# Mamba cross-attention block followed by a routed and shared mixture of experts

A Trainium2 kernel in raw Bass, and a series of changes to it. Each change is traced through the code, then its result is given.

`mamba_inputs` carries 32 tiles (4 batches of 8 channel tiles) through a software pipeline in which `steps` gives every engine the same turns and `on_tile` runs each stage a fixed lag behind. TensorE does the projections into PSUM, ScalarE the activations, VectorE the gate statistics and the convolution, GpSimd the step sizes, and the sync queue loads and stores. `selective_scan` then runs the state recurrence for 16 states per tile, with VectorE scanning and TensorE summing the products in PSUM. `shared_pass` routes the tokens, applies the shared expert with weights split into a head and a rest, and gathers the routed outputs; `experts` computes the routed experts. Many buffers are rings of two or four slots, and explicit semaphores, most of which count tiles, steps or loads, order producers, readers and overwriters.

## The inputs

The reference program's inputs, by name, type and shape:

~~~text
x: float32 [4, 1024, 1024]
ctx_1024: float32 [4, 1024, 512]
g_xattn: float32 [1]
g_ffn: float32 [1]
L0_xattn_in_proj_w: float32 [1024, 512]
L0_xattn_conv_w: float32 [1024, 4]
L0_xattn_conv_b: float32 [1024]
L0_xattn_x_proj_w: float32 [64, 1024]
L0_xattn_dt_proj_w: float32 [1024, 32]
L0_xattn_dt_proj_b: float32 [1024]
L0_xattn_A_log: float32 [1024, 16]
L0_xattn_D: float32 [1024]
L0_ffn_gate_w: float32 [32, 1024]
L0_ffn_gate_bias: float32 [32]
L0_ffn_w1: float32 [32, 1024, 512]
L0_ffn_w2: float32 [32, 512, 1024]
L0_ffn_w3: float32 [32, 1024, 512]
L0_ffn_shared_gate: float32 [1024, 1024]
L0_ffn_shared_up: float32 [1024, 1024]
L0_ffn_shared_down: float32 [1024, 1024]
~~~

## The kernel

This version passes the check below. Parts that the changes do not touch are left out, as marked.

~~~python
from contextlib import ExitStack
import concourse.bass as bass
from concourse import mybir
P = 128
B, L, DM = 4, 1024, 512
DI, NST, DR, DC = 1024, 16, 32, 4
H, F, FS = 1024, 512, 1024
NE, TOPK, NG, TG = 32, 4, 4, 2
CAP = 2 * (2 * 512 * TOPK // NE)
NT = B * L
SCALE, EPS = 2.0, 1e-5
ET = DI // P
KD = DM // P
KH = H // P
TT = NT // P
ST = NE * CAP // P
TPE = CAP // P
HB = 512
NEWTON = 3
ROOT = 3 + 3 * NEWTON
CHOICE = 21
ROUTE = CHOICE + 5
DROPPED = 1 << 16
ALU = mybir.AluOpType
ACT = mybir.ActivationFunctionType
# ... lines 26 to 29 left out
AX = mybir.AxisListType.X
def after(eng, sem, value):
    if isinstance(value, int):
        if value > 0:
            eng.wait_ge(sem, value)
    else:
        assert value.min_val > 0
        eng.wait_ge(sem, value)
# ... lines 38 to 44 left out
class Semaphores(list):
# ... lines 46 to 51 left out
    def __call__(self, name):
        self.append(self.nc.alloc_semaphore(name))
        return self[-1]
# ... lines 55 to 57 left out
    def start(self, turn):
        self.turn, self.n = turn, 0
# ... lines 60 to 63 left out
    def then(self, ins, gate=None):
        ins.then_inc(self.sem, 1)
        self.n += 1
        self.eng.wait_ge(self.sem, self.turn * self.per + self.n)
        if gate is not None:
            self.eng.sem_inc(gate, 1)
# ... lines 70 to 77 left out
def mamba_inputs(nc, io, dr):
    with ExitStack() as ctx:
        sb = lambda name, shape, dt=F32: ctx.enter_context(nc.sbuf_tensor(name, shape, dt))
        sem = Semaphores(nc, ctx)
        DT, LOG, SR = ET + 2, ET + 4, 4
# ... lines 83 to 103 left out
        psX = [ctx.enter_context(nc.psum_tensor(f"psX{i}", [P, L], F32)) for i in range(2)]
        psT = ctx.enter_context(nc.psum_tensor("psT", [P, L], F32))
        psD = ctx.enter_context(nc.psum_tensor("psD", [DR + 2 * NST, L], F32))
# ... lines 107 to 130 left out
        s_szst = [sem(f"p1_gate_stored{i}") for i in range(2)]
        s_ch = sem("p1_dve_steps")
        s_gate = sem("p1_dve_gate")
        s_a = sem("p1_a")
        s_a2 = sem("p1_a2")
        s_ast = sem("p1_a_stored")
        s_low = sem("p1_rounded_away")
        block = ctx.enter_context(nc.Block())
        def behind(b, et, lag):
            b, et = b + (et - lag) // ET, (et - lag) % ET
            if isinstance(b, int) and not 0 <= b < B:
                return None
            return b, et, b * ET + et
        def steps(eng, body):
            def batch(b):
                for et in range(ET):
                    body(b, et)
            batch(0)
            batch(1)
            with eng.Fori(2, B) as b:
                batch(b)
            batch(B)
            batch(B + 1)
        def on_tile(b, et, lag, do):
            tile = behind(b, et, lag)
            if tile is not None:
                do(*tile)
        def u_at(b, et, start=0, size=L):
            return u[:, bass.ds(((b % 2) * ET + et) * L + start, size)]
        @block.sync
        def _(sp):
            sp.dma_start(w_in[:], io["w_in"].rearrange("(k p) e -> p k e", p=P)).then_inc(s_w2, 16)
            def load_ctx(b):
                after(sp, s_psx, (b - 1) * ET)
                sp.dma_start(ctxT[:, bass.ds((b % 2) * KD * L, KD * L)].rearrange("p (k l) -> p k l", k=KD),
                             io["ctxT"][b].rearrange("(k p) l -> p k l", p=P)).then_inc(s_ctx, 16)
            load_ctx(0)
            for dst, src in ((w_x[:], io["w_x"].rearrange("(t p) k -> p t k", p=P)), (w_dt[:], io["w_dt"]),
                             (conv_w[:], io["conv_w"].rearrange("(t p) k -> p t k", p=P)),
                             (conv_b[:], io["conv_b"]), (dt_b[:], io["dt_b"]),
                             (a_neg[:], io["a_log_d"].rearrange("(t p) k -> p t k", p=P))):
                sp.dma_start(dst, src).then_inc(s_w, 16)
            def load_x(b, et, q):
                after(sp, s_szst[et % 2], (b * (ET // 2) + et // 2) * 16)
                sp.dma_start(xz[:, et % 2, :], io["x"][b, et * P:(et + 1) * P, :]).then_inc(s_xz[et % 2], 16)
            def store_gate(b, et, q):
                sp.wait_ge(s_sz, q + 1)
                sp.dma_start(dr["sz"][q], xz[:, et % 2, :]).then_inc(s_szst[et % 2], 16)
            def store_u(b, et, q):
                sp.wait_ge(s_u, q + 1)
                sp.dma_start(dr["u"][q], u_at(b, et)).then_inc(s_ust[et], 16)
            def store_bc(b):
                sp.wait_ge(s_xd, b + 1)
                for c in range(2):
                    sp.dma_start(dr["bc"][b, :, c, :], xd[DR + c * NST:DR + (c + 1) * NST, :]).then_inc(s_xdst, 16)
            def store_steps(b, et, q):
                sp.wait_ge(s_dl, q + 1)
                sp.dma_start(dr["dl"][q], rbuf[:, et % SR, :]).then_inc(s_st[et % SR], 16)
                sp.wait_ge(s_du, q + 1)
                sp.dma_start(dr["du"][q], ebuf[:, et % SR, :]).then_inc(s_st[et % SR], 16)
            def step(b, et):
                if et == 0 and not (isinstance(b, int) and not 0 < b < B):
# ... lines 193 to 206 left out
            for s in s_st:
                sp.wait_ge(s, 32 * B * ET // SR)
            for s in s_szst:
                sp.wait_ge(s, 16 * B * ET // 2)
        @block.tensor
        def _(pe):
            pe.wait_ge(s_w2, 16)
            def in_proj(b, et, q):
                if et == 0:
                    pe.wait_ge(s_ctx, b * 16 + 16)
                after(pe, s_pad, q - 1)
                for hb in range(2):
                    for k in range(KD):
                        mm = pe.matmul(psX[et % 2][:, hb * HB:(hb + 1) * HB], w_in[:, k, et * P:(et + 1) * P],
                                       ctxT[:, bass.ds((b % 2) * KD * L + k * L + hb * HB, HB)],
                                       start=(k == 0), stop=(k == KD - 1))
                mm.then_inc(s_psx, 1)
            def dt_proj(b, et, q):
                if et == 0:
                    pe.wait_ge(s_xd, b + 1)
                after(pe, s_abs, q)
                for hb in range(2):
                    mm = pe.matmul(psT[:, hb * HB:(hb + 1) * HB], w_dt[:, et * P:(et + 1) * P],
                                   xd[0:DR, hb * HB:(hb + 1) * HB], start=True, stop=True)
                mm.then_inc(s_dt, 1)
            def x_proj(b, et, q):
                pe.wait_ge(s_u, q + 1)
                if et == 0:
                    after(pe, s_xd, b)
                for hb in range(2):
                    mm = pe.matmul(psD[:, hb * HB:(hb + 1) * HB], w_x[:, et, :], u_at(b, et, hb * HB, HB),
                                   start=(et == 0), stop=(et == ET - 1))
                mm.then_inc(s_xp, 1)
            def step(b, et):
                on_tile(b, et, 0, in_proj)
                if isinstance(b, int) and b == 0 and et == 1:
                    pe.wait_ge(s_w, 16 * 6)
                on_tile(b, et, DT, dt_proj)
                on_tile(b, et, 2, x_proj)
            steps(pe, step)
        @block.scalar
        def _(act):
            act.wait_ge(s_w, 16 * 6)
            act.activation(a_neg[:, :, 0:NST], a_neg[:, :, 0:NST], ACT.Exp).then_inc(s_a, 1)
            act.wait_ge(s_pad0, 1)
            def low_rank(b):
                act.wait_ge(s_xp, b * ET + ET)
                after(act, s_xdst, b * 32)
                act.activation(xd[:, :], psD[:, :], ACT.Copy).then_inc(s_xd, 1)
            def u_silu(b, et, q):
                act.wait_ge(s_conv, q + 1)
                after(act, s_ust[et], b * 16)
                after(act, s_du, q - 2 * ET + 2)
                act.activation(u_at(b, et), conv[:, et % 2, :], ACT.Silu).then_inc(s_u, 1)
            def z_silu(b, et, q):
                act.wait_ge(s_z, q + 1)
                act.activation(xz[:, et % 2, :], xz[:, et % 2, :], ACT.Silu, bias=rstd[:, et % 2, 1:2],
                               scale=rstd[:, et % 2, 0:1]).then_inc(s_sz, 1)
            def pad(b, et, q):
                act.wait_ge(s_psx, q + 1)
                after(act, s_conv, q - 1)
                after(act, s_u, q - 1)
                act.activation(conv[:, et % 2, :], psX[et % 2][:, :], ACT.Identity, bias=conv_b[:, et:et + 1],
                               scale=conv_w[:, et, DC - 1:DC])
                act.activation(xpad[:, et % 2, DC - 1:DC - 1 + L], psX[et % 2][:, :], ACT.Copy).then_inc(s_pad, 1)
            def softplus(b, et, q):
                act.wait_ge(s_dt, q + 1)
                after(act, s_st[et % SR], (b * (ET // SR) + et // SR) * 32)
                act.activation(rbuf[:, et % SR, :], psT[:, :], ACT.Relu, bias=dt_b[:, et:et + 1])
                act.activation(ebuf[:, et % SR, :], psT[:, :], ACT.Abs, bias=dt_b[:, et:et + 1]).then_inc(s_abs, 1)
                if et % 2:
                    act.wait_ge(s_abs, q + 1)
                    for e in (et - 1, et):
                        act.activation(ebuf[:, e % SR, :], ebuf[:, e % SR, :], ACT.Exp, scale=-1.0).then_inc(s_exp, 1)
                    act.wait_ge(s_exp, q + 1)
                    after(act, s_dl, q - SR + 1)
                    for e in (et - 1, et):
                        act.activation(lbuf[:, e % SR, :], ebuf[:, e % SR, :], ACT.Ln, bias=1.0).then_inc(s_ln, 1)
            def step(b, et):
                if et == 2 and not (isinstance(b, int) and not 0 < b <= B):
                    low_rank(b - 1)
                on_tile(b, et, 0, pad)
                on_tile(b, et, 1, u_silu)
                on_tile(b, et, 0, z_silu)
                on_tile(b, et, DT, softplus)
            steps(act, step)
        @block.vector
        def _(dve):
            dve.memset(xpad[:, :, 0:DC - 1], 0.0).then_inc(s_pad0, 1)
            st = Steps(dve, s_ch, DC + ROOT)
            def gate_stats(b, et, q):
                st.start(q)
                dve.wait_ge(s_xz[et % 2], (b * (ET // 2) + et // 2) * 16 + 16)
                dve.bn_stats(stats[:, 0:6], xz[:, et % 2, 0:HB])
                st.then(dve.bn_stats(stats[:, 6:12], xz[:, et % 2, HB:L]), s_gate)
                st.then(dve.bn_aggr(mv[:, :], stats[:, :]))
                after(dve, s_sz, q - 1)
                inverse_root(st, dve, rstd[:, et % 2, 0:1], mv[:, 1:2], root)
                dve.scalar_tensor_tensor(out=rstd[:, et % 2, 1:2], in0=mv[:, 0:1], scalar=-1.0,
                                         in1=rstd[:, et % 2, 0:1], op0=ALU.mult, op1=ALU.mult).then_inc(s_z, 1)
            def convolve(b, et, q):
                dve.wait_ge(s_pad, q + 1)
                c = conv[:, et % 2, :]
                for k in range(DC - 1):
                    tap = dve.scalar_tensor_tensor(out=c, in0=xpad[:, et % 2, k:k + L], scalar=conv_w[:, et, k:k + 1],
                                                   in1=c, op0=ALU.mult, op1=ALU.add)
                    if k < DC - 2:
                        st.then(tap)
                    else:
                        tap.then_inc(s_conv, 1)
                st.end()
            def correction(b, et, q):
                dve.wait_ge(s_exp, q + 1)
                after(dve, s_lc, q - 1)
                dve.tensor_scalar(cbuf[:, et % 2, :], ebuf[:, et % SR, :], 1.0, 1.0, ALU.add, ALU.subtract)\
                    .then_inc(s_cor, 1)
            def step(b, et):
                on_tile(b, et, 0, gate_stats)
                if isinstance(b, int) and b == 0 and et == 0:
                    dve.wait_ge(s_a, 1)
                    dve.tensor_scalar(a_neg[:, :, 0:NST], a_neg[:, :, 0:NST], -1.0, None, ALU.mult).then_inc(s_a2, 1)
                on_tile(b, et, LOG, correction)
                on_tile(b, et, 0, convolve)
            steps(dve, step)
        @block.gpsimd
        def _(pool):
            def delta(b, et, q):
                e = et % SR
                pool.wait_ge(s_cor, q + 1)
                pool.tensor_tensor(cbuf[:, et % 2, :], ebuf[:, e, :], cbuf[:, et % 2, :], ALU.subtract).then_inc(s_low, 1)
                pool.wait_ge(s_low, q + 1)
                pool.wait_ge(s_ln, q + 1)
                pool.tensor_tensor(lbuf[:, e, :], lbuf[:, e, :], cbuf[:, et % 2, :], ALU.add).then_inc(s_lc, 1)
                pool.wait_ge(s_lc, q + 1)
                pool.tensor_tensor(rbuf[:, e, :], rbuf[:, e, :], lbuf[:, e, :], ALU.add).then_inc(s_dl, 1)
                pool.wait_ge(s_dl, q + 1)
                pool.tensor_tensor(ebuf[:, e, :], rbuf[:, e, :], u_at(b, et), ALU.mult).then_inc(s_du, 1)
            steps(pool, lambda b, et: on_tile(b, et, LOG, delta))
def selective_scan(nc, io, dr):
    with ExitStack() as ctx:
        sb = lambda name, shape, dt=F32: ctx.enter_context(nc.sbuf_tensor(name, shape, dt))
        sem = Semaphores(nc, ctx)
        NU = B * ET
        HR, IR = 4, 4
        HALF = ET // 2
        GATED, SPREAD, COPIED, SKIPPED = 1, (3, 6), 10, 10
# ... lines 353 to 367 left out
        da = [ctx.enter_context(nc.psum_tensor(f"da{i}", [P, L], F32)) for i in range(2)]
        psy = ctx.enter_context(nc.psum_tensor("psy", [P, L], F32))
        pst = ctx.enter_context(nc.psum_tensor("pst", [P, ET, P], F32))
# ... lines 371 to 389 left out
        def _(sp):
# ... lines 391 to 393 left out
                sp.dma_start(ad[:, par, :], dr["a"][i % ET]).then_inc(s_ld[par], 16)
            def load_bc(b, n):
                sp.dma_start(bc[:, n], dr["bc"][b, n].partition_broadcast(P)).then_inc(s_bc[n], 16)
            def store(i, b, et):
                sp.wait_ge(s_x1, i + 1)
                sp.dma_start(dr["x1"][b].rearrange("(t p) (e c) -> e p t c", p=P, c=P)[et], xo[:]).then_inc(s_xst, 16)
            sp.dma_start(ident[:], io["ident"]).then_inc(s_c, 16)
            sp.dma_start(gate[:], io["g_x"].partition_broadcast(P)).then_inc(s_c, 16)
            load_steps(0, 0)
            for n in range(NST):
                load_bc(0, n)
                if n == NST // 2:
                    sp.dma_start(ut[:], dr["u"][0]).then_inc(s_ut, 16)
            def batch(b):
# ... lines 408 to 429 left out
                            load_bc(b + 1, n)
            turns(sp, B, batch, last=True)
            store(NU - 1, B - 1, ET - 1)
            sp.wait_ge(s_xst, 16 * NU)
        @block.scalar
        def _(act):
            act.wait_ge(s_c, 32)
            act.activation(gate[:], gate[:], ACT.Tanh).then_inc(s_gate, 1)
            def copy_out(i):
                act.wait_ge(s_tr, 2 * i + 2)
                after(act, s_xst, i * 16)
                act.activation(xo[:], pst[:], ACT.Copy).then_inc(s_x1, 1)
            def pair(j):
                for par in range(2):
                    i = j * 2 + par
                    first = isinstance(j, int) and i == 0
                    act.wait_ge(s_ld[par], j * 48 + 48)
                    for n in range(NST):
                        after(act, s_scan, i * NST + n - 1)
                        act.activation(da[n % 2][:, :], dl[:, par, :], ACT.Exp, scale=ad[:, par, n:n + 1]).then_inc(s_da, 1)
                        if n == 2:
                            if not first:
                                act.wait_ge(s_ys, (i - 1) * NST + SKIPPED + 2)
                            act.activation(skip[:], ident[:], ACT.Copy, scale=ad[:, par, NST:NST + 1]).then_inc(s_skip, 1)
                        if n == COPIED and not first:
                            copy_out(i - 1)
            turns(act, NU // 2, pair)
            copy_out(NU - 1)
        @block.gpsimd
        def _(pool):
            def pair(j):
                for par in range(2):
                    i = j * 2 + par
                    pool.wait_ge(s_ld[par], j * 48 + 48)
                    for n in range(NST):
                        pool.wait_ge(s_bc[n], (j // (ET // 2)) * 16 + 16)
                        after(pool, s_scan, i * NST + n - IR + 1)
                        pool.tensor_tensor(dbu[:, n % IR, :], du[:, par, :], bc[:, n, 0, :], ALU.mult).then_inc(s_dbu, 1)
            turns(pool, NU // 2, pair)
        @block.vector
        def _(dve):
            def times_c(i, n):
                dve.wait_ge(s_scan, i * NST + n + 1)
                after(dve, s_ys, i * NST + n - 1)
                dve.tensor_tensor(hc[:, n % 2, :], h[:, n % HR, :], bc[:, n, 1, :], ALU.mult).then_inc(s_hc, 1)
            def gate_unit(i):
                dve.wait_ge(s_szl, i * 16 + 16)
                dve.wait_ge(s_ys, i * NST + NST)
                after(dve, s_tr, 2 * i)
                dve.scalar_tensor_tensor(out=yt[:, :], in0=psy[:, :], scalar=gate[:, 0:1], in1=sz[:],
                                         op0=ALU.mult, op1=ALU.mult).then_inc(s_gated, 1)
            def pair(j):
                for par in range(2):
                    i = j * 2 + par
                    first = isinstance(j, int) and i == 0
                    for n in range(NST):
                        dve.wait_ge(s_da, i * NST + n + 1)
                        dve.wait_ge(s_dbu, i * NST + n + 1)
                        after(dve, s_hc, i * NST + n - HR + 1)
                        dve.tensor_tensor_scan(h[:, n % HR, :], da[n % 2][:, :], dbu[:, n % IR, :], 0.0, ALU.mult,
                                               ALU.add).then_inc(s_scan, 1)
                        if n:
                            times_c(i, n - 1)
                        elif not first:
                            times_c(i - 1, NST - 1)
                        if n == GATED and not first:
                            gate_unit(i - 1)
            dve.wait_ge(s_gate, 1)
            turns(dve, NU // 2, pair)
            times_c(NU - 1, NST - 1)
            gate_unit(NU - 1)
        @block.tensor
        def _(pe):
            pe.wait_ge(s_c, 32)
            def spread(i, half):
                if half == 0:
                    pe.wait_ge(s_gated, i + 1)
                    pe.wait_ge(s_xl, i * 16 + 16)
                    after(pe, s_x1, i)
                for t in range(half * HALF, (half + 1) * HALF):
                    pe.matmul(pst[:, t, :], yt[:, t * P:(t + 1) * P], ident[:], start=True, stop=False)
                    mm = pe.matmul(pst[:, t, :], ident[:], xl[:, t, :], start=False, stop=True)
                mm.then_inc(s_tr, 1)
            def pair(j):
                for par in range(2):
                    i = j * 2 + par
                    first = isinstance(j, int) and i == 0
                    for n in range(NST):
                        if n == 0:
                            after(pe, s_gated, i)
                        pe.wait_ge(s_hc, i * NST + n + 1)
                        for hb in range(2):
                            mm = pe.matmul(psy[:, hb * HB:(hb + 1) * HB], ident[:], hc[:, n % 2, hb * HB:(hb + 1) * HB],
                                           start=(n == 0), stop=(n == NST - 1))
                        mm.then_inc(s_ys, 1)
                        if n in SPREAD and not first:
                            spread(i - 1, SPREAD.index(n))
                        if n == SKIPPED:
                            pe.wait_ge(s_skip, i + 1)
                            pe.wait_ge(s_ut, i * 16 + 16)
                            for hb in range(2):
                                pe.matmul(psy[:, hb * HB:(hb + 1) * HB], skip[:], ut[:, hb * HB:(hb + 1) * HB],
                                          start=False, stop=False)
            turns(pe, NU // 2, pair)
            spread(NU - 1, 0)
            spread(NU - 1, 1)
def shared_pass(nc, io, dr, part, slots, weights, out=None):
    route = part == 0
    with ExitStack() as ctx:
        nm = lambda name: f"{name}_s{part}"
        sb = lambda name, shape, dt=F32: ctx.enter_context(nc.sbuf_tensor(nm(name), shape, dt))
        ps = lambda name, shape: ctx.enter_context(nc.psum_tensor(nm(name), shape, F32))
        named = Semaphores(nc, ctx)
        sem = lambda name: named(nm(name))
        EG = NE // NG
        KF = HB // P
        WN = KH * HB
# ... lines 547 to 580 left out
            si = sb("si", [P, 2, TOPK], I32)
        else:
            x1t = sb("x1t", [P, 2, H])
            y = raw[:].rearrange("p r (k h) -> p r k h", h=H)
            si = sb("si", [P, 2, TOPK], I32)
        SUMS = TOPK + 1
        NC = 8 if route else 2
        s_c = sem("constants")
        s_raw = [sem(f"matrix_loaded{i}") for i in range(2)]
        s_whi, s_wlo = sem("matrix_heads"), sem("matrix_rests")
        s_tanh = sem("gate_tanh")
        s_x = [sem(f"x_loaded{i}") for i in range(2)]
        s_acl = [sem(f"acc_loaded{i}") for i in range(2)]
        s_xnst = [sem(f"xn_stored{i}") for i in range(2)]
        s_acst = [sem(f"acc_stored{i}") for i in range(2)]
# ... lines 596 to 617 left out
        def split(j, par):
            t = j * 2 + par
            i = isinstance(t, int)
            return t, i and t == 0, i and t < 2, i and t == TT - 1
        @block.sync
        def _(sp):
            consts = [(ident[:], io["ident"]), (gate[:], io["g_f"].partition_broadcast(P))]
            if route:
                consts += [(tri[:], io["tri"]), (iota[:], io["iota"].partition_broadcast(P)),
                           (lower[:].rearrange("p a b -> p (a b)"), io["lower"].partition_broadcast(P)),
                           (bias[:], io["gate_b"].partition_broadcast(P)), (tok[:], io["tok"]),
                           (gw[:], io["gate_w"].rearrange("(k p) e -> p k e", p=P))]
            for dst, src in consts:
                sp.dma_start(dst, src).then_inc(s_c, 16)
            def load(t, par):
                sp.dma_start(xt[:, par, :], x1[t] if route else xnd[t]).then_inc(s_x[par], 16)
            def store(t, par):
                sp.wait_ge(*((s_ac, t + 1) if route else (s_sum, t * SUMS + SUMS)))
                sp.dma_start(dr["acc"][t] if route else o[t], ac[:, par, :]).then_inc(s_acst[par], 16)
            load(0, 0)
            cols = slice(part * HB, (part + 1) * HB)
            for m, src in enumerate((io["w_sg"][:, cols], io["w_su"][:, cols], io["w_sd"][cols, :])):
                if m == 2:
                    sp.wait_ge(s_wlo, 1)
                sp.dma_start(raw[:, m % 2, :].rearrange("p (k f) -> p k f", k=KF if m == 2 else KH),
                             src.rearrange("(k p) f -> p k f", p=P)).then_inc(s_raw[m % 2], 16)
            if route:
                sp.wait_ge(s_init, 1)
                sp.dma_start(dr["tab"].rearrange("(p s) o -> p (s o)", p=P), zero[:]).then_inc(s_tab, 16)
            def pair(j):
                for par in range(2):
                    t, first, early, last = split(j, par)
# ... lines 650 to 666 left out
        if route:
            @block.gpsimd
            def _(pool):
                pool.memset(ones[:], 1.0)
                pool.memset(run[:], 0.0)
                pool.memset(step[:], 2 * P)
                pool.memset(zero[:], 0).then_inc(s_init, 1)
                pool.wait_ge(s_tab, 16)
                pool.wait_ge(s_c, 16 * NC)
                def pair(j):
                    for par in range(2):
                        t, first, early, last = split(j, par)
                        if not (isinstance(j, int) and j == 0):
                            pool.wait_ge(s_sct[par], j * 16 * TOPK)
                            pool.tensor_tensor(tok[:, par:par + 1], tok[:, par:par + 1], step[:], ALU.add).then_inc(s_tok, 1)
                            pool.wait_ge(s_tok, t - 1)
                        pool.wait_ge(s_slot, t + 1)
                        pool.sem_inc(s_carry, 1)
                        for k in range(TOPK):
                            pool.indirect_dma_start(dr["tab"], bass.IndirectOffsetOnAxis(ap=si[:, par, k:k + 1], axis=0),
                                                    tok[:, par:par + 1], None, bounds_check=NE * CAP - 1,
                                                    oob_is_err=False).then_inc(s_sct[par], 16)
                turns(pool, TT // 2, pair)
                for s in s_sct:
                    pool.wait_ge(s, 16 * TOPK * TT // 2)
        else:
            @block.gpsimd
            def _(pool):
                pool.wait_ge(s_zero, 1)
                def pair(j):
                    for par in range(2):
                        t = j * 2 + par
                        after(pool, s_sum, (t - 2) * SUMS + TOPK if not isinstance(t, int) or t >= 2 else 0)
                        pool.tensor_copy(si[:, par, :], slots[:, bass.ds(t * TOPK, TOPK)]).then_inc(s_si, 1)
                        pool.wait_ge(s_si, t + 1)
                        pool.sem_inc(s_carry, 1)
                        for k in range(TOPK):
                            pool.indirect_dma_start(y[:, par, k, :], None, dr["ob"],
                                                    bass.IndirectOffsetOnAxis(ap=si[:, par, k:k + 1], axis=0),
                                                    bounds_check=NE * CAP - 1, oob_is_err=False).then_inc(s_y[par], 16)
                turns(pool, TT // 2, pair)
        @block.tensor
        def _(pe):
            pe.wait_ge(s_c, 16 * NC)
            if route:
                pe.wait_ge(s_init, 1)
            def x_transpose(t, par, j):
# ... lines 714 to 720 left out
                mm.then_inc(s_xtr, 1)
            def product(dst, lhs, rhs, done):
                for n, (l, r) in enumerate(zip(lhs, rhs)):
                    pe.matmul(dst, l[0], r[0], start=(n == 0), stop=False)
                    pe.matmul(dst, l[0], r[1], start=False, stop=False)
                    mm = pe.matmul(dst, l[1], r[0], start=False, stop=(n == len(lhs) - 1))
                if done is not None:
                    mm.then_inc(done, 1)
            def up(dst, m, par, done):
                product(dst[:], [[xT[:, par, c, k, :] for c in range(2)] for k in range(KH)],
                        [[wsp[:, m, c, k * HB:(k + 1) * HB] for c in range(2)] for k in range(KH)], done)
# ... lines 732 to 737 left out
                            s_d if hb else None)
            def pair(j):
                for par in range(2):
                    t, first, early, last = split(j, par)
                    pe.wait_ge(s_xlo, 2 * t + 2)
                    if first:
                        pe.wait_ge(s_wlo, 1)
                    after(pe, s_sg, t)
                    up(psG, 0, par, s_g)
                    if route:
                        after(pe, s_posr, t)
                        for k in range(KH):
                            mm = pe.matmul(psR[:, 0:NE], xTf[:, par, k, :], gw[:, k, :], start=(k == 0), stop=(k == KH - 1))
                        mm.then_inc(s_lg, 1)
                    if first:
                        pe.wait_ge(s_wlo, 2)
                    else:
                        h_transpose(t - 1)
                    after(pe, s_h, t)
                    up(psU, 1, par, s_u)
                    if not last:
                        x_transpose(t + 1, 1 - par, j + par)
                    if first:
                        pe.wait_ge(s_wlo, 3)
                    else:
                        down(t - 1)
                    if route:
                        pe.wait_ge(s_mask, t + 1)
                        if not first:
                            pe.wait_ge(s_run, t)
                        pe.matmul(psR[:, NE:2 * NE], tri[:], mask[:], start=True, stop=False)
                        pe.matmul(psR[:, NE:2 * NE], ones[:], run[:], start=False, stop=True).then_inc(s_pos, 1)
            def h_transpose(t):
                pe.wait_ge(s_h, t + 1)
                after(pe, s_hlo, t)
                for k in range(KF):
                    mm = pe.transpose(psH[:, k, :], sg[:, k * P:(k + 1) * P], ident[:])
                mm.then_inc(s_htr, 1)
            x_transpose(0, 0, 0)
            turns(pe, TT // 2, pair, last=True)
            h_transpose(TT - 1)
            down(TT - 1)
        @block.scalar
        def _(act):
            act.wait_ge(s_c, 16 * NC)
            act.activation(gate[:], gate[:], ACT.Tanh).then_inc(s_tanh, 1)
            def x_head(t, par):
                act.wait_ge(s_xtr, t + 1)
                after(act, s_u, t - 1)
                for hb in range(2):
                    ks = slice(4 * hb, 4 * hb + 4)
                    act.activation(xT[:, par, 0, ks, :], psX[:, hb], ACT.Copy).then_inc(s_xhi, 1)
                    if route:
                        act.activation(xTf[:, par, ks, :], psX[:, hb], ACT.Copy).then_inc(s_xhi, 1)
            def pair(j):
                for par in range(2):
# ... lines 794 to 796 left out
                    if route:
                        act.wait_ge(s_lg, t + 1)
                        if not first:
                            act.wait_ge(s_ch, (t - 1) * ROUTE + 1)
                        act.activation(th[:], psR[:, 0:NE], ACT.Tanh, scale=0.5).then_inc(s_th, 1)
                    if not first:
                        h_head(t - 1)
# ... lines 804 to 808 left out
            def h_head(t):
                act.wait_ge(s_htr, t + 1)
                after(act, s_d, t)
                act.activation(hT[:, 0], psH[:], ACT.Copy).then_inc(s_hhi, 1)
            def scaled_out(t, j, par):
                act.wait_ge(s_d, t + 1)
                after(act, s_acst[par], j * 16)
                act.activation(ac[:, par, :], psO[:], ACT.Copy, scale=gate[:, 0:1]).then_inc(s_ac, 1)
            x_head(0, 0)
            for m in range(3):
                act.wait_ge(s_raw[m % 2], 16 * (m // 2 + 1))
                act.activation(wsp[:, m, 0, :], raw[:, m % 2, :], ACT.Copy).then_inc(s_whi, 1)
            act.wait_ge(s_tanh, 1)
            turns(act, TT // 2, pair, last=True, first=2)
            if route:
                scaled_out(TT - 2, TT // 2 - 1, 0)
            h_head(TT - 1)
            if route:
                scaled_out(TT - 1, TT // 2 - 1, 1)
        @block.vector
        def _(dve):
            f32 = lambda ap: ap.bitcast(F32)
            XH = 4 if route else 2
# ... lines 832 to 837 left out
            def h_rest(t):
                dve.wait_ge(s_hhi, t + 1)
                dve.tensor_tensor(hT[:, 1], psH[:], f32(hT[:, 0]), ALU.subtract).then_inc(s_hlo, 1)
            def multiply(t):
                dve.wait_ge(s_sg, t + 1)
                dve.wait_ge(s_u, t + 1)
                dve.tensor_tensor(sg[:], sg[:], psU[:], ALU.mult).then_inc(s_h, 1)
            def finish(t, j, par):
                dve.wait_ge(s_d, t + 1)
                dve.wait_ge(s_acl[par], j * 32 + 32)
                dve.scalar_tensor_tensor(out=x1t[:, par, :], in0=psO[:], scalar=gate[:, 0:1], in1=x1t[:, par, :],
                                         op0=ALU.mult, op1=ALU.add).then_inc(s_half, 1)
                dve.wait_ge(s_y[par], j * 16 * TOPK + 16 * TOPK)
                for k in range(TOPK):
                    if k:
                        dve.wait_ge(s_sum, t * SUMS + k)
                    dve.scalar_tensor_tensor(out=ac[:, par, :], in0=y[:, par, k, :], scalar=weights[:, bass.ds(t * TOPK + k, 1)],
                                             in1=ac[:, par, :], op0=ALU.mult, op1=ALU.add).then_inc(s_sum, 1)
                dve.wait_ge(s_half, t + 1)
                dve.wait_ge(s_sum, t * SUMS + TOPK)
                dve.tensor_tensor(ac[:, par, :], ac[:, par, :], x1t[:, par, :], ALU.add).then_inc(s_sum, 1)
            dve.wait_ge(s_c, 16 * NC)
            dve.wait_ge(s_tanh, 1)
            if route:
                st = Steps(dve, s_ch, ROUTE)
                ln = Steps(dve, s_ln, ROOT + 2)
            def norm(t, j, par):
# ... lines 865 to 873 left out
                dve.tensor_scalar(xn[:, par, :], xt[:, par, :], mv[:, 0:1], rstd[:], ALU.subtract,
                                  ALU.mult).then_inc(s_xn, 1)
                ln.end()
            def choose(t):
# ... lines 878 to 900 left out
                after(dve, s_pos, t)
                dve.tensor_reduce(mask[:], oh[:].rearrange("p k e -> p e k"), AX, ALU.add).then_inc(s_mask, 1)
                st.then(dve.tensor_tensor(ow[:], oh[:], scores[:].unsqueeze(1).to_broadcast([P, TOPK, NE]), ALU.mult))
                st.then(dve.tensor_reduce(w4[:], ow[:], AX, ALU.add))
# ... lines 905 to 909 left out
            def queue(t, j, par):
                st.resume(t, CHOICE)
                dve.wait_ge(s_pos, t + 1)
                dve.tensor_tensor(ow[:], oh[:], psR[:, NE:2 * NE].unsqueeze(1).to_broadcast([P, TOPK, NE]),
                                  ALU.mult).then_inc(s_posr, 1)
                dve.wait_ge(s_mask, t + 1)
                dve.wait_ge(s_posr, t + 1)
                dve.tensor_tensor(run[:], run[:], mask[:], ALU.add).then_inc(s_run, 1)
                dve.wait_ge(s_run, t + 1)
                st.then(dve.tensor_reduce(pos[:], ow[:], AX, ALU.add))
# ... lines 920 to 945 left out
            if route:
                dve.wait_ge(s_init, 1)
                dve.tensor_scalar(gate2[:], gate[:], SCALE, None, ALU.mult)
                norm(0, 0, 0)
            x_rest(0, 0)
            for m in range(3):
                dve.wait_ge(s_whi, m + 1)
                dve.tensor_tensor(wsp[:, m, 1, :], raw[:, m % 2, :], f32(wsp[:, m, 0, :]), ALU.subtract).then_inc(s_wlo, 1)
            if not route:
                dve.wait_ge(s_wlo, 3)
                dve.memset(y, 0.0).then_inc(s_zero, 1)
            turns(dve, TT // 2, pair, last=True, first=2)
            if route:
                queue(TT - 1, TT // 2 - 1, 1)
            else:
                finish(TT - 2, TT // 2 - 1, 0)
            h_rest(TT - 1)
            if not route:
                finish(TT - 1, TT // 2 - 1, 1)
def experts(nc, io, dr):
    with ExitStack() as ctx:
        sb = lambda name, shape, dt=F32: ctx.enter_context(nc.sbuf_tensor(name, shape, dt))
        ps = lambda name, shape: ctx.enter_context(nc.psum_tensor(name, shape, F32))
        sem = Semaphores(nc, ctx)
        KF = F // P
        WN = KH * F
        IR, WR, XT = 4, 4, 4
# ... lines 973 to 1005 left out
        ROUNDS = [("h", 0, 0), ("x", 0, 0), ("x", 0, 1), ("h", 1, 0), ("x", 1, 0), ("x", 1, 1)]
        NR = len(ROUNDS)
        HEAD = 2 * TPE
# ... lines 1009 to 1018 left out
        def _(sp):
            tab = dr["tab"].rearrange("(s p) o -> s p o", p=P)
            def load_ids(s, r):
                sp.dma_start(ids[:, r:r + 1], tab[s]).then_inc(s_ids[r], 16)
            def load_matrix(e, j, x, m):
                c = (3 * x + m) % 2
                after(sp, s_wlo, 3 * e + m - 1)
                src = (io["w1"], io["w3"], io["w2"])[m][e]
                sp.dma_start(raw[:, c, :].rearrange("p (k f) -> p k f", k=KF if m == 2 else KH),
                             src.rearrange("(k p) f -> p k f", p=P)).then_inc(s_raw[c], 16)
            sp.dma_start(ident[:], io["ident"]).then_inc(s_c, 16)
            for r in range(IR):
                load_ids(r, r)
            load_matrix(0, 0, 0, 0)
            load_matrix(0, 0, 0, 1)
            def expert(e, j, x):
                first, last = isinstance(e, int) and e == 0, isinstance(e, int) and e == NE - 1
                load_matrix(e, j, x, 2)
                if not last:
                    nj, nx = (j, x + 1) if x + 1 < XT else (j + 1, 0)
                    load_matrix(e + 1, nj, nx, 0)
# ... lines 1040 to 1060 left out
        def _(pool):
            def expert(e, j, x):
                for t in range(TPE):
                    pool.wait_ge(s_ids[(TPE * x + t) % IR], (e // 2) * 16 + 16)
                    if isinstance(e, int) and e < 2:
                        pool.wait_ge(s_tr, 2 * t + 2) if e else None
                    else:
                        pool.wait_ge(s_tr, HEAD + (e - 2) * NR + (3 if t == 0 else 6))
                    pool.sem_inc(s_carry, 1)
                    r = (TPE * x + t) % IR
                    pool.indirect_dma_start(xg[:, t, :], None, dr["xn"],
                                            bass.IndirectOffsetOnAxis(ap=ids[:, r:r + 1], axis=0),
                                            bounds_check=NT - 1, oob_is_err=False).then_inc(s_gat[t], 16)
            turns(pool, NE // XT, four(expert))
        @block.tensor
        def _(pe):
            pe.wait_ge(s_c, 16)
            def transpose_round(kind, t, hb, n, bank, e):
                if kind == "h":
# ... lines 1080 to 1086 left out
                mm.then_inc(s_tr, 1)
            def product(dst, lhs, rhs, done):
                for n, (l, r) in enumerate(zip(lhs, rhs)):
                    pe.matmul(dst, l[0], r[0], start=(n == 0), stop=False)
# ... lines 1091 to 1169 left out
        def _(dve):
            def rest(kind, t, n, bank, dst, e):
                dve.wait_ge(s_thi, n + 1)
                dve.tensor_tensor(dst[:, 1], psT[bank][:], f32(dst[:, 0]), ALU.subtract).then_inc(s_tlo, 1)
            def matrix_rest(e, j, x, m):
                c, slot = (3 * x + m) % 2, (3 * x + m) % WR
                dve.wait_ge(s_whi, 3 * e + m + 1)
                dve.tensor_tensor(wsp[:, slot, 1, :], raw[:, c, :], f32(wsp[:, slot, 0, :]), ALU.subtract).then_inc(s_wlo, 1)
            def out_half(e, t):
                dve.wait_ge(s_d, 4 * e + 2 * t + 2)
                after(dve, s_obst[t], e * 16)
                dve.tensor_copy(ob[:, t, HB:H], psO[1][:]).then_inc(s_ob, 1)
            def expert(e, j, x):
                last = isinstance(e, int) and e == NE - 1
                nj, nx = (j, x + 1) if x + 1 < XT else (j + 1, 0)
                matrix_rest(e, j, x, 2)
                if not last:
                    matrix_rest(e + 1, nj, nx, 0)
                for t in range(TPE):
                    dve.wait_ge(s_sg, TPE * e + t + 1)
                    dve.wait_ge(s_u, TPE * e + t + 1)
                    dve.tensor_tensor(sg[:, t, :], sg[:, t, :], psU[t][:], ALU.mult).then_inc(s_h, 1)
                splits(dve, e, rest)
                out_half(e, 0)
                if not last:
                    matrix_rest(e + 1, nj, nx, 1)
                out_half(e, 1)
            for n in range(HEAD):
                rest("x", n // 2, n, n % 2, xT[:, n // 2, :, 4 * (n % 2):4 * (n % 2) + 4, :], None)
            matrix_rest(0, 0, 0, 0)
            matrix_rest(0, 0, 0, 1)
            turns(dve, NE // XT, four(expert), last=True)
def program(nc, io, out):
    dt = lambda name, shape, t=F32: nc.dram_tensor(name, shape, t, kind="Internal").ap()
# ... lines 1204 to 1209 left out
    with (nc.sbuf_tensor("slots", [P, TT * TOPK], I32) as slots, nc.sbuf_tensor("weights", [P, TT * TOPK], F32) as weights):
# ... lines 1211 to 1213 left out
def kernel(x, ctx_1024, g_xattn, g_ffn, L0_xattn_in_proj_w, L0_xattn_conv_w, L0_xattn_conv_b, L0_xattn_x_proj_w,
# ... lines 1215 to 1232 left out
    io = {k: nc.dram_tensor("in_" + k, a.shape, mybir.dt.from_np(a.dtype), kind="ExternalInput").ap()
          for k, a in arrays.items()}
    out = nc.dram_tensor("out", (B, L, H), F32, kind="ExternalOutput").ap()
# ... lines 1236 to 1239 left out
~~~

## The check

Each version is built for the chip and then run in the instruction-level simulator with its race detector on. The run must end, and the outputs must be finite and agree with the reference within bounds. A version can fail by a data race (a PSUM bank conflict among them), a semaphore race, a deadlock, NaN or inf, wrong values, a read of memory that it has not written, or a refusal by the build. The simulator fills memory that was never written with NaN and refuses most reads of bytes that still belong to an earlier tile.

## Change 1, to the kernel above

~~~diff
--- before.py
+++ after.py
@@ -134,7 +134,7 @@
         s_a = sem("p1_a")
         s_a2 = sem("p1_a2")
         s_ast = sem("p1_a_stored")
-        s_low = sem("p1_rounded_away")
+        s_cst = sem("p1_correction_steps")
         block = ctx.enter_context(nc.Block())
         def behind(b, et, lag):
             b, et = b + (et - lag) // ET, (et - lag) % ET
@@ -265,9 +265,6 @@
             def pad(b, et, q):
                 act.wait_ge(s_psx, q + 1)
                 after(act, s_conv, q - 1)
-                after(act, s_u, q - 1)
-                act.activation(conv[:, et % 2, :], psX[et % 2][:, :], ACT.Identity, bias=conv_b[:, et:et + 1],
-                               scale=conv_w[:, et, DC - 1:DC])
                 act.activation(xpad[:, et % 2, DC - 1:DC - 1 + L], psX[et % 2][:, :], ACT.Copy).then_inc(s_pad, 1)
             def softplus(b, et, q):
                 act.wait_ge(s_dt, q + 1)
@@ -293,7 +290,8 @@
         @block.vector
         def _(dve):
             dve.memset(xpad[:, :, 0:DC - 1], 0.0).then_inc(s_pad0, 1)
-            st = Steps(dve, s_ch, DC + ROOT)
+            st = Steps(dve, s_ch, 5 + ROOT)
+            cs = Steps(dve, s_cst, 1)
             def gate_stats(b, et, q):
                 st.start(q)
                 dve.wait_ge(s_xz[et % 2], (b * (ET // 2) + et // 2) * 16 + 16)
@@ -306,20 +304,24 @@
                                          in1=rstd[:, et % 2, 0:1], op0=ALU.mult, op1=ALU.mult).then_inc(s_z, 1)
             def convolve(b, et, q):
                 dve.wait_ge(s_pad, q + 1)
+                after(dve, s_u, q - 1)
                 c = conv[:, et % 2, :]
-                for k in range(DC - 1):
-                    tap = dve.scalar_tensor_tensor(out=c, in0=xpad[:, et % 2, k:k + L], scalar=conv_w[:, et, k:k + 1],
-                                                   in1=c, op0=ALU.mult, op1=ALU.add)
-                    if k < DC - 2:
-                        st.then(tap)
-                    else:
-                        tap.then_inc(s_conv, 1)
+                st.then(dve.tensor_scalar(c, xpad[:, et % 2, 0:L], conv_w[:, et, 0:1], conv_b[:, et:et + 1],
+                                          ALU.mult, ALU.add))
+                for k in range(1, DC - 1):
+                    st.then(dve.scalar_tensor_tensor(out=c, in0=xpad[:, et % 2, k:k + L], scalar=conv_w[:, et, k:k + 1],
+                                                     in1=c, op0=ALU.mult, op1=ALU.add))
+                dve.scalar_tensor_tensor(out=c, in0=xpad[:, et % 2, DC - 1:DC - 1 + L],
+                                         scalar=conv_w[:, et, DC - 1:DC], in1=c, op0=ALU.mult,
+                                         op1=ALU.add).then_inc(s_conv, 1)
                 st.end()
             def correction(b, et, q):
+                cs.start(q)
                 dve.wait_ge(s_exp, q + 1)
                 after(dve, s_lc, q - 1)
-                dve.tensor_scalar(cbuf[:, et % 2, :], ebuf[:, et % SR, :], 1.0, 1.0, ALU.add, ALU.subtract)\
-                    .then_inc(s_cor, 1)
+                c = cbuf[:, et % 2, :]
+                cs.then(dve.tensor_scalar(c, ebuf[:, et % SR, :], 1.0, 1.0, ALU.add, ALU.subtract))
+                dve.tensor_tensor(c, ebuf[:, et % SR, :], c, ALU.subtract).then_inc(s_cor, 1)
             def step(b, et):
                 on_tile(b, et, 0, gate_stats)
                 if isinstance(b, int) and b == 0 and et == 0:
@@ -331,11 +333,9 @@
         @block.gpsimd
         def _(pool):
             def delta(b, et, q):
+                pool.wait_ge(s_ln, q + 1)
+                pool.wait_ge(s_cor, q + 1)
                 e = et % SR
-                pool.wait_ge(s_cor, q + 1)
-                pool.tensor_tensor(cbuf[:, et % 2, :], ebuf[:, e, :], cbuf[:, et % 2, :], ALU.subtract).then_inc(s_low, 1)
-                pool.wait_ge(s_low, q + 1)
-                pool.wait_ge(s_ln, q + 1)
                 pool.tensor_tensor(lbuf[:, e, :], lbuf[:, e, :], cbuf[:, et % 2, :], ALU.add).then_inc(s_lc, 1)
                 pool.wait_ge(s_lc, q + 1)
                 pool.tensor_tensor(rbuf[:, e, :], rbuf[:, e, :], lbuf[:, e, :], ALU.add).then_inc(s_dl, 1)
~~~

The change moves the first convolution step from ScalarE's `pad` to VectorE's `convolve`, and the subtraction on `cbuf` from `delta` to `correction`, with new step counters. Two things are to be checked: whether `5 + ROOT` and the `cs` count of 1 match the steps taken per tile, and whether `conv` and `cbuf` are overwritten only after their earlier readers have finished.

`then` waits for `self.turn * self.per + self.n`, so `per` must equal the steps of one tile. The kernel above has `DC + ROOT` = 16, with two `st.then` calls in `gate_stats`, those of `inverse_root` and two in `convolve`. The new `convolve` makes three: the `tensor_scalar` and the taps `k` = 1 and 2. One more call meets one more count, `5 + ROOT` = 17. `cs.start(q)` is followed by one `cs.then`, so tile q ends at q + 1 with a count of 1.

`conv` has two slots. Tile q reuses the slot of tile q - 2, whose reader `u_silu` raises `s_u` to q - 1, and `after(dve, s_u, q - 1)` stands before the `tensor_scalar`. That `u_silu` waits for `s_conv` of its own tile and for `s_ust` and `s_du` counts of tiles further back, so the wait closes no circle.

The last reader of a `cbuf` slot is the addition that raises `s_lc`; `after(dve, s_lc, q - 1)` covers tile q - 2. The subtraction carries `s_cor`, and `delta` waits for it at q + 1 before `ebuf` is overwritten.

Verdict: it passes the check.

Result: the version passed the check.

## Change 2, to the kernel above

~~~diff
--- before.py
+++ after.py
@@ -331,11 +331,9 @@
         @block.gpsimd
         def _(pool):
             def delta(b, et, q):
+                pool.wait_ge(s_ln, q + 1)
+                pool.wait_ge(s_cor, q + 1)
                 e = et % SR
-                pool.wait_ge(s_cor, q + 1)
-                pool.tensor_tensor(cbuf[:, et % 2, :], ebuf[:, e, :], cbuf[:, et % 2, :], ALU.subtract).then_inc(s_low, 1)
-                pool.wait_ge(s_low, q + 1)
-                pool.wait_ge(s_ln, q + 1)
                 pool.tensor_tensor(lbuf[:, e, :], lbuf[:, e, :], cbuf[:, et % 2, :], ALU.add).then_inc(s_lc, 1)
                 pool.wait_ge(s_lc, q + 1)
                 pool.tensor_tensor(rbuf[:, e, :], rbuf[:, e, :], lbuf[:, e, :], ALU.add).then_inc(s_dl, 1)
~~~

The change removes from `delta` the GpSimd subtraction of `cbuf` from `ebuf` with its `s_low` wait, and puts the waits on `s_ln` and `s_cor` first. Two things are to be checked: whether `correction` has finished reading `ebuf` before `delta` overwrites it, and whether `cbuf` holds the rounding correction of `ebuf` when it is added to `lbuf`.

`correction` reads `ebuf` in one `tensor_scalar`, and that instruction carries the increment of `s_cor`. `delta` now begins with `pool.wait_ge(s_ln, q + 1)` and `pool.wait_ge(s_cor, q + 1)`, ahead of the product that writes `ebuf`. VectorE's read and ScalarE's `Ln` read have both finished by then, so the overwriting is ordered.

Let e stand for `ebuf`, which is exp(-|x|). `correction` stores (e + 1) - 1 in `cbuf`, which is e as rounded by the sum 1 + e. The deleted GpSimd line replaced this with e minus that value, the small part lost to rounding. No remaining line does so, and `cbuf` still holds nearly e itself.

`delta` then forms ln(1 + e) + e in `lbuf`. At x = 0 this is 1.693 where 0.693 belongs; at x = -2 it is 0.262 against 0.127. Added to the `Relu` part in `rbuf`, it makes the step sizes too large. `store_steps` writes these to `dr["dl"]`, and their product with `u` to `dr["du"]`, so the scan works on wrong steps.

Verdict: it gives wrong values.

Result: the version gave wrong values.

~~~text
output 0 (4, 1024, 1024): relative error 8.119e-02 (under 2e-2 is asked for); farthest at (3, 134, 213): 2.222421407699585 for -16.782018661499023
~~~

## Change 3, on top of change 1

~~~diff
--- before.py
+++ after.py
@@ -157,6 +157,12 @@
                 do(*tile)
         def u_at(b, et, start=0, size=L):
             return u[:, bass.ds(((b % 2) * ET + et) * L + start, size)]
+        def tail(q):
+            return isinstance(q, int) and q >= B * ET - LOG
+        def times_u(eng, b, et, q):
+            eng.wait_ge(s_dl, q + 1)
+            after(eng, s_du, q)
+            eng.tensor_tensor(ebuf[:, et % SR, :], rbuf[:, et % SR, :], u_at(b, et), ALU.mult).then_inc(s_du, 1)
         @block.sync
         def _(sp):
             sp.dma_start(w_in[:], io["w_in"].rearrange("(k p) e -> p k e", p=P)).then_inc(s_w2, 16)
@@ -328,6 +334,7 @@
                     dve.wait_ge(s_a, 1)
                     dve.tensor_scalar(a_neg[:, :, 0:NST], a_neg[:, :, 0:NST], -1.0, None, ALU.mult).then_inc(s_a2, 1)
                 on_tile(b, et, LOG, correction)
+                on_tile(b, et, LOG + 1, lambda b, et, q: times_u(dve, b, et, q) if tail(q) else None)
                 on_tile(b, et, 0, convolve)
             steps(dve, step)
         @block.gpsimd
@@ -339,8 +346,8 @@
                 pool.tensor_tensor(lbuf[:, e, :], lbuf[:, e, :], cbuf[:, et % 2, :], ALU.add).then_inc(s_lc, 1)
                 pool.wait_ge(s_lc, q + 1)
                 pool.tensor_tensor(rbuf[:, e, :], rbuf[:, e, :], lbuf[:, e, :], ALU.add).then_inc(s_dl, 1)
-                pool.wait_ge(s_dl, q + 1)
-                pool.tensor_tensor(ebuf[:, e, :], rbuf[:, e, :], u_at(b, et), ALU.mult).then_inc(s_du, 1)
+                if not tail(q):
+                    times_u(pool, b, et, q)
             steps(pool, lambda b, et: on_tile(b, et, LOG, delta))
 def selective_scan(nc, io, dr):
     with ExitStack() as ctx:
~~~

The change moves the final multiply by `u` of the last `LOG` tiles from GpSimd to VectorE, through the helpers `tail` and `times_u`. Two things are to be checked: whether each tile is multiplied by exactly one engine, with `s_du` rising in tile order, and whether VectorE's wait on `s_dl` can always be met by a GpSimd that itself waits on `s_cor`.

`LOG` is 12, so `tail` holds for integers q of at least 32 - 12 = 20. `delta` runs at lag 12: `batch(1)` gives it tiles 0 to 3, the `Fori` tiles 4 to 19 with a q that is no integer, and `batch(B)` and `batch(B + 1)` tiles 20 to 31. GpSimd therefore multiplies tiles 0 to 19. VectorE's call runs at lag 13; the two last batches give it tiles 19 to 31, and 19 fails the bound. That makes 20 + 12 = 32 products, and `after(eng, s_du, q)` holds each behind the q earlier ones, across engines too.

VectorE issues `correction` for tile q one step before `times_u` for q. The `s_cor` value that GpSimd needs thus comes from work ahead of VectorE's wait on `s_dl`. GpSimd also needs `s_ln`; `softplus` of tile q + 1 at most supplies it, and its slot's earlier product, tile q - 3, was issued three steps before. No wait points forward.

`s_dl` rises only after `delta` has passed `s_cor` and `s_ln`, so the readers of `ebuf` are done.

Verdict: it passes the check.

Result: the version passed the check.

## Change 4, to the kernel above

~~~diff
--- before.py
+++ after.py
@@ -397,8 +397,6 @@
             def store(i, b, et):
                 sp.wait_ge(s_x1, i + 1)
                 sp.dma_start(dr["x1"][b].rearrange("(t p) (e c) -> e p t c", p=P, c=P)[et], xo[:]).then_inc(s_xst, 16)
-            sp.dma_start(ident[:], io["ident"]).then_inc(s_c, 16)
-            sp.dma_start(gate[:], io["g_x"].partition_broadcast(P)).then_inc(s_c, 16)
             load_steps(0, 0)
             for n in range(NST):
                 load_bc(0, n)
@@ -433,6 +431,8 @@
             sp.wait_ge(s_xst, 16 * NU)
         @block.scalar
         def _(act):
+            act.dma_start(gate[:], io["g_x"].partition_broadcast(P)).then_inc(s_c, 16)
+            act.dma_start(ident[:], io["ident"]).then_inc(s_c, 16)
             act.wait_ge(s_c, 32)
             act.activation(gate[:], gate[:], ACT.Tanh).then_inc(s_gate, 1)
             def copy_out(i):
~~~

The change issues the loads of `gate` and `ident` in `selective_scan` from ScalarE's queue instead of the sync queue, in the opposite order. Two things are to be checked: whether every first reader of `gate` and `ident` is ordered behind `s_c` at 32, and whether no remaining sync-queue work relies on those two loads having been issued ahead of it.

Each of the two loads adds 16 to `s_c`, and the printed waits on it ask for 32, the sum of both. ScalarE executes `act.wait_ge(s_c, 32)` before its in-place `Tanh` on `gate` and before `skip` is made from `ident`. TensorE's first line is `pe.wait_ge(s_c, 32)`, ahead of every matmul with `ident`. VectorE reads `gate` in `gate_unit`, behind `dve.wait_ge(s_gate, 1)`, which the `Tanh` raises. With no wait at 16, the exchanged order of the loads cannot matter. The increments come from the DMA engines, so ScalarE's wait on loads that it issued itself can be met.

The printed sync-queue lines count on other semaphores: `s_ld`, `s_bc`, `s_ut` and `s_xst`, with `store` waiting for `s_x1`. None of them names `s_c`, `gate` or `ident`. The Trainium skill's page "DMA: Bandwidth & Descriptors" states that sharing a queue does not order two DMAs and that a plain load may be issued from ScalarE. Their place ahead in the sync queue therefore did not guarantee to the later loads here that these two had landed.

Verdict: it passes the check.

Result: the version passed the check.

## Change 5, on top of change 3

~~~diff
--- before.py
+++ after.py
@@ -346,8 +346,8 @@
                 pool.tensor_tensor(lbuf[:, e, :], lbuf[:, e, :], cbuf[:, et % 2, :], ALU.add).then_inc(s_lc, 1)
                 pool.wait_ge(s_lc, q + 1)
                 pool.tensor_tensor(rbuf[:, e, :], rbuf[:, e, :], lbuf[:, e, :], ALU.add).then_inc(s_dl, 1)
-                if not tail(q):
-                    times_u(pool, b, et, q)
+                pool.wait_ge(s_dl, q + 1)
+                pool.tensor_tensor(ebuf[:, e, :], rbuf[:, e, :], u_at(b, et), ALU.mult).then_inc(s_du, 1)
             steps(pool, lambda b, et: on_tile(b, et, LOG, delta))
 def selective_scan(nc, io, dr):
     with ExitStack() as ctx:
~~~

The change makes `delta` on GpSimd multiply `ebuf` for every tile again, while VectorE keeps its `times_u` call for tail tiles. Two things are to be checked: whether each `ebuf` slot has one ordered writer before `store_steps` sends it out, and whether `s_du` rises exactly once per tile so that its waits name the right product.

VectorE still calls `times_u` at lag `LOG + 1` wherever `tail(q)` holds, which means tiles 20 to 31. `delta` no longer tests `tail`, so GpSimd multiplies all 32 tiles. For tile 20 GpSimd waits for `s_dl` at 21 and writes `ebuf[:, 0, :]`. VectorE waits for `s_dl` at 21 and for `s_du` at 20, then writes the same slot.

`s_du` reaches 20 with GpSimd's product of tile 19, and `s_dl` reaches 21 with the addition that precedes the product of tile 20. Both of VectorE's waits can pass while GpSimd's product of tile 20 is still being written. No line orders the two writes, which is a data race on `ebuf`, at the first tile with two writers.

The second place holds another fault. `s_du` rises twice per tail tile, to 44 where 32 tiles exist. Tile 20 alone can lift it to 22, the value that `store_steps` awaits for tile 21, so a store could send out an exponential on a chip. The unordered writes of tile 20 come first, since this fault begins with their second increment.

Verdict: it fails with a data race.

Result: the version failed with a data race.

~~~text
RaceCondition: Single-core race (core 0)
WRITE(ebuf) without proper synchronization with prior op WRITE(ebuf) which is Pool instruction #68, but this WRITE is only synchronized with Pool instructions through #67.
Prior Instruction I-3435 :  PL TensorTensor wait:S[p1_delta]>=21 out=[dt.float32@ebuf_set:[[4096, 128], [1, 1024]]] in=[dt.float32@rbuf_set:[[4096, 128], [1, 1024]], dt.float32@u_set+4096:[[16384, 128], [1, 1024]]] op=AluOpType.mult  update:S[p1_du]++1
Current Instruction I-3168 : DVE TensorTensor wait:S[p1_du]>=20 out=[dt.float32@ebuf_set:[[4096, 128], [1, 1024]]] in=[dt.float32@rbuf_set:[[4096, 128], [1, 1024]], dt.float32@u_set+4096:[[16384, 128], [1, 1024]]] op=AluOpType.mult  update:S[p1_du]++1
~~~

## Change 6, on top of change 3

~~~diff
--- before.py
+++ after.py
@@ -591,6 +591,7 @@
             y = raw[:].rearrange("p r (k h) -> p r k h", h=H)
             si = sb("si", [P, 2, TOPK], I32)
         SUMS = TOPK + 1
+        halves = (slice(0, WN // 2), slice(WN // 2, WN))
         NC = 8 if route else 2
         s_c = sem("constants")
         s_raw = [sem(f"matrix_loaded{i}") for i in range(2)]
@@ -628,14 +629,6 @@
             return t, i and t == 0, i and t < 2, i and t == TT - 1
         @block.sync
         def _(sp):
-            consts = [(ident[:], io["ident"]), (gate[:], io["g_f"].partition_broadcast(P))]
-            if route:
-                consts += [(tri[:], io["tri"]), (iota[:], io["iota"].partition_broadcast(P)),
-                           (lower[:].rearrange("p a b -> p (a b)"), io["lower"].partition_broadcast(P)),
-                           (bias[:], io["gate_b"].partition_broadcast(P)), (tok[:], io["tok"]),
-                           (gw[:], io["gate_w"].rearrange("(k p) e -> p k e", p=P))]
-            for dst, src in consts:
-                sp.dma_start(dst, src).then_inc(s_c, 16)
             def load(t, par):
                 sp.dma_start(xt[:, par, :], x1[t] if route else xnd[t]).then_inc(s_x[par], 16)
             def store(t, par):
@@ -644,10 +637,12 @@
             load(0, 0)
             cols = slice(part * HB, (part + 1) * HB)
             for m, src in enumerate((io["w_sg"][:, cols], io["w_su"][:, cols], io["w_sd"][cols, :])):
-                if m == 2:
-                    sp.wait_ge(s_wlo, 1)
-                sp.dma_start(raw[:, m % 2, :].rearrange("p (k f) -> p k f", k=KF if m == 2 else KH),
-                             src.rearrange("(k p) f -> p k f", p=P)).then_inc(s_raw[m % 2], 16)
+                blocks = (KF if m == 2 else KH) // 2
+                for half in range(2):
+                    if m == 2:
+                        sp.wait_ge(s_wlo, half + 1)
+                    sp.dma_start(raw[:, m % 2, halves[half]].rearrange("p (k f) -> p k f", k=blocks),
+                                 src.rearrange("(h k p) f -> h p k f", h=2, p=P)[half]).then_inc(s_raw[m % 2], 16)
             if route:
                 sp.wait_ge(s_init, 1)
                 sp.dma_start(dr["tab"].rearrange("(p s) o -> p (s o)", p=P), zero[:]).then_inc(s_tab, 16)
@@ -699,6 +694,8 @@
         else:
             @block.gpsimd
             def _(pool):
+                pool.wait_ge(s_wlo, 6)
+                pool.memset(y, 0.0).then_inc(s_zero, 1)
                 pool.wait_ge(s_zero, 1)
                 def pair(j):
                     for par in range(2):
@@ -748,7 +745,7 @@
                     t, first, early, last = split(j, par)
                     pe.wait_ge(s_xlo, 2 * t + 2)
                     if first:
-                        pe.wait_ge(s_wlo, 1)
+                        pe.wait_ge(s_wlo, 2)
                     after(pe, s_sg, t)
                     up(psG, 0, par, s_g)
                     if route:
@@ -757,7 +754,7 @@
                             mm = pe.matmul(psR[:, 0:NE], xTf[:, par, k, :], gw[:, k, :], start=(k == 0), stop=(k == KH - 1))
                         mm.then_inc(s_lg, 1)
                     if first:
-                        pe.wait_ge(s_wlo, 2)
+                        pe.wait_ge(s_wlo, 4)
                     else:
                         h_transpose(t - 1)
                     after(pe, s_h, t)
@@ -765,7 +762,7 @@
                     if not last:
                         x_transpose(t + 1, 1 - par, j + par)
                     if first:
-                        pe.wait_ge(s_wlo, 3)
+                        pe.wait_ge(s_wlo, 6)
                     else:
                         down(t - 1)
                     if route:
@@ -786,6 +783,14 @@
             down(TT - 1)
         @block.scalar
         def _(act):
+            consts = [(gate[:], io["g_f"].partition_broadcast(P)), (ident[:], io["ident"])]
+            if route:
+                consts += [(tri[:], io["tri"]), (iota[:], io["iota"].partition_broadcast(P)),
+                           (lower[:].rearrange("p a b -> p (a b)"), io["lower"].partition_broadcast(P)),
+                           (bias[:], io["gate_b"].partition_broadcast(P)), (tok[:], io["tok"]),
+                           (gw[:], io["gate_w"].rearrange("(k p) e -> p k e", p=P))]
+            for dst, src in consts:
+                act.dma_start(dst, src).then_inc(s_c, 16)
             act.wait_ge(s_c, 16 * NC)
             act.activation(gate[:], gate[:], ACT.Tanh).then_inc(s_tanh, 1)
             def x_head(t, par):
@@ -823,8 +828,9 @@
                 act.activation(ac[:, par, :], psO[:], ACT.Copy, scale=gate[:, 0:1]).then_inc(s_ac, 1)
             x_head(0, 0)
             for m in range(3):
-                act.wait_ge(s_raw[m % 2], 16 * (m // 2 + 1))
-                act.activation(wsp[:, m, 0, :], raw[:, m % 2, :], ACT.Copy).then_inc(s_whi, 1)
+                for half in range(2):
+                    act.wait_ge(s_raw[m % 2], 32 * (m // 2) + 16 * (half + 1))
+                    act.activation(wsp[:, m, 0, halves[half]], raw[:, m % 2, halves[half]], ACT.Copy).then_inc(s_whi, 1)
             act.wait_ge(s_tanh, 1)
             turns(act, TT // 2, pair, last=True, first=2)
             if route:
@@ -956,11 +962,10 @@
                 norm(0, 0, 0)
             x_rest(0, 0)
             for m in range(3):
-                dve.wait_ge(s_whi, m + 1)
-                dve.tensor_tensor(wsp[:, m, 1, :], raw[:, m % 2, :], f32(wsp[:, m, 0, :]), ALU.subtract).then_inc(s_wlo, 1)
-            if not route:
-                dve.wait_ge(s_wlo, 3)
-                dve.memset(y, 0.0).then_inc(s_zero, 1)
+                for half in range(2):
+                    dve.wait_ge(s_whi, 2 * m + half + 1)
+                    dve.tensor_tensor(wsp[:, m, 1, halves[half]], raw[:, m % 2, halves[half]],
+                                      f32(wsp[:, m, 0, halves[half]]), ALU.subtract).then_inc(s_wlo, 1)
             turns(dve, TT // 2, pair, last=True, first=2)
             if route:
                 queue(TT - 1, TT // 2 - 1, 1)
@@ -1033,10 +1038,12 @@
                 src = (io["w1"], io["w3"], io["w2"])[m][e]
                 sp.dma_start(raw[:, c, :].rearrange("p (k f) -> p k f", k=KF if m == 2 else KH),
                              src.rearrange("(k p) f -> p k f", p=P)).then_inc(s_raw[c], 16)
-            sp.dma_start(ident[:], io["ident"]).then_inc(s_c, 16)
-            for r in range(IR):
+            for r in range(TPE):
                 load_ids(r, r)
             load_matrix(0, 0, 0, 0)
+            sp.dma_start(ident[:], io["ident"]).then_inc(s_c, 16)
+            for r in range(TPE, IR):
+                load_ids(r, r)
             load_matrix(0, 0, 0, 1)
             def expert(e, j, x):
                 first, last = isinstance(e, int) and e == 0, isinstance(e, int) and e == NE - 1
~~~

The change splits the `shared_pass` weight loads and splits into halves, moves the constant loads to ScalarE's queue and the memset of `y` to GpSimd, and reorders the first loads in `experts`. Two things are to be checked: whether each `s_raw` value waited for proves that its own half has landed, and whether `s_wlo` at 6 covers every read of `raw` before `y` overwrites it.

The sync queue issues both halves of matrix 0 one after the other, with no wait between them, since only `m == 2` waits for `s_wlo`. Both add 16 to the same semaphore, `s_raw[0]`. ScalarE's first wait, with m = 0 and half = 0, asks for 32 * 0 + 16 * 1 = 16, and its `Copy` then reads `raw[:, 0, halves[0]]`.

The Trainium skill's page "DMA: Bandwidth & Descriptors" says that a DMA runs on up to 16 engines that finish independently, and that two DMAs in flight on one semaphore can fill each other's count. The value 16 can be the whole second half, or a mixture of both. It proves nothing about the first half, so the wait is a semaphore race, and on a chip ScalarE could read bytes not yet landed. Matrix 1 repeats the fault on `s_raw[1]`; matrix 0 is met first.

At the other place VectorE raises `s_wlo` 3 * 2 = 6 times, each after a read of `raw` that itself follows ScalarE's `s_whi`. The value 6 covers every read before the memset of `y`.

Verdict: it fails with a semaphore race.

Result: the version failed with a semaphore race.

~~~text
SemaphoreRace: Activation (I-6496) waits for semaphore $101 matrix_loaded0_s0 >= 16, which can be met by SP (I-5640) (incremented it to 16) and also by SP (I-5641) (incremented it to 32): on hardware the wait may pass after either.
~~~
